# A change to a kernel

A Trainium2 kernel in raw Bass. Each change is traced through the code before it is run; then its result is given, and at the end why.

## The inputs

From the reference program:

~~~python
kernel_name = 'mk_prb_d2_jaxref_r8_1b3f9f'
~~~

The reference program's inputs, by name, type and shape:

~~~text
L0_attn_seq: float32 [4, 256, 256]
L0_attn_w_norm: float32 [256]
L0_attn_w_qkv: float32 [256, 6144]
L0_attn_w_out: float32 [2048, 256]
L0_attn_pm: float32 [2, 32, 16, 64]
L0_ffn_weight: float32 [256, 256]
L0_ffn_bias: float32 [256]
L0_ffn_ln_gamma: float32 [256]
L0_ffn_ln_beta: float32 [256]
L1_attn_w_qkv: float32 [2560, 256]
L1_attn_w_o: float32 [256, 2048]
L1_ffn_w_fc: float32 [1024, 256]
L1_ffn_w_proj: float32 [256, 1024]
~~~

## The kernel

This version passes the check below. Parts that the changes do not touch are left out, as marked.

~~~python
from contextlib import ExitStack
import numpy as np
import concourse.bass as bass
from concourse import mybir
F32 = mybir.dt.float32
F32R = mybir.dt.float32r
BF16 = mybir.dt.bfloat16
ALU = mybir.AluOpType
ACT = mybir.ActivationFunctionType
AX = mybir.AxisListType
P = 128
B, SEQ, DIM = 4, 256, 256
KC = DIM // P
H, DH = 32, 64
HKV = 4
HG = H // HKV
HC = H * DH // P
QKV1 = (H + 2 * HKV) * DH
FF = 4 * DIM
THETA = 10000.0
EPS_LN, EPS_BIT = 1e-5, 1e-6
EPS_RMS = float(np.finfo(np.float32).eps)
# ... lines 23 to 25 left out
RING = 6
ITS = B * HKV
UNITS = 6
C_ID, C_MASK, C_EVEN, C_ONE, C_QC, C_QS, C_KC, C_KS = (P * i for i in range(8))
C_ALL = 8 * P
def constants():
# ... lines 32 to 38 left out
    for t in range(2):
# ... lines 40 to 43 left out
        at = DH * t
        c[:, C_QC + at:C_QC + at + DH] = cc * np.float32(DH ** -0.5)
        c[:, C_QS + at:C_QS + at + DH] = ss * np.float32(DH ** -0.5)
        c[:, C_KC + at:C_KC + at + DH] = cc
# ... lines 48 to 57 stand in the diff
HI = {u: sum(w in ("qkvT", "yT1") for w, _ in ORDER[:n + 1]) for u, n in UNIT.items()}
def released(engine, n):
    return sum(RELEASES[what] == engine for what, _ in ORDER[:n + 1])
def build(nc, seq, w_qkv0, w_out0, pm, w_ffn0, bias0, w_qkv1, w_o1, w_fc, w_proj, vec, const, out):
    with ExitStack() as ctx:
        def sb(name, shape, dt=F32):
            return ctx.enter_context(nc.sbuf_tensor(name, shape, dt))
        def sem(name):
            return ctx.enter_context(nc.semaphore(name))
        bank = [ctx.enter_context(nc.psum_tensor(f"bank{i}", [P, 512], F32)) for i in range(8)]
        cst = sb("cst", [P, C_ALL])
        ident = cst[:, C_ID:C_ID + P]
        ident_b = sb("ident_b", [P, P], BF16)
        mask_b = sb("mask_b", [P, 4, P], BF16)
# ... lines 72 to 88 stand in the diff
        base = (nc.sbuf_base + 63) // 64 * 64
        ends = [0]
        def at(name, offset, shape, dt=F32):
# ... lines 92 to 97 stand in the diff
        projT = at("projT", 64 * K, [P, FF // P, DIM], F32R)
        woT = [at(f"woT_{w}", 72 * K + 16 * K * i, [P, HC, DIM], F32R) for i, w in enumerate(("hi", "lo"))]
        blk_v = at("blk_v", 72 * K, [P, HC * 68])
        small = at("small", 77 * K, [P, 4, 2 * H * B])
        probT0 = at("probT0", 81 * K, [2 * H + 1, B * P])
        xrT = at("xrT", 83 * K, [P, KC, B * P])
# ... lines 104 to 110 stand in the diff
        v = [at(f"v{i}", 111 * K + K // 2 * i, [P, 2, DH]) for i in range(2)]
        oT = [at(f"oT_{w}", 112 * K + 4 * K * i, [P, 4, SEQ], F32R) for i, w in enumerate(("hi", "lo"))]
        nat_qkv = at("nat_qkv", 120 * K, [P, QKV1 // P, DIM])
# ... lines 114 to 118 left out
        probT = [at(f"probT{i}", 146 * K + 2 * K * i, [P, 512]) for i in range(3)]
# ... lines 120 to 126 stand in the diff
        nat_fc = at("nat_fc", 180 * K, [P, FF // P, DIM])
        nat_o = at("nat_o", 172 * K, [P, 2, H * DH])
        nat_ffn0 = at("nat_ffn0", 172 * K, [P, 2, DIM])
        ffn0T = at("ffn0T", 174 * K, [P, KC, DIM], F32R)
# ... lines 131 to 137 stand in the diff
        s_dve, s_pool = sem("s_dve"), sem("s_pool")
        filled = sem("filled")
        rel = {"act": sem("rel_act"), "dve": sem("rel_dve")}
        full_done, x_hi = sem("full_done"), sem("x_hi")
        hi_done = sem("hi_done")
# ... lines 143 to 158 stand in the diff
        qn_done, kn_done = sem("qn_done"), sem("kn_done")
        s_full, s_max, s_exp, t_full, t_done, pv_done = (sem(n) for n in
                                                         ("s_full", "s_max", "s_exp", "t_full", "t_done", "pv_done"))
        rs_done, normed, oT_hi = sem("rs_done"), sem("normed"), sem("oT_hi")
        stored = sem("stored")
# ... lines 164 to 177 left out
            iteration(ITS - 1, 1, LAST)
# ... lines 179 to 187 stand in the diff
            for w in range(2):
                for d in range(2):
                    sp.dma_start(pmn[:, w, :, d, :], pm[w, :, 0:2, :]).then_inc(ld["pm"], 16)
            wq0_cols = w_qkv0.rearrange("(c p) n -> p c n", p=P)
            piece = H * DH // WQ0_PIECES
            for i in range(WQ0_PIECES):
                sp.dma_start(wq0[:, :, piece * i:piece * i + piece],
                             wq0_cols[:, :, piece * i:piece * i + piece]).then_inc(ld_wq0[i], 16)
# ... lines 196 to 208 stand in the diff
            sp.dma_start(out.rearrange("b (p e) d -> p b e d", e=2), x[:, :, :, :]).then_inc(stored, 16)
            sp.wait_ge(stored, 16)
        @block.scalar
        def _(act):
            act.dma_start(vecs[:, :, :], vec).then_inc(ld["vec"], 16)
            act.dma_start(m0[2 * H:2 * H + 1, :], bias0.rearrange("(a n) -> a n", a=1)).then_inc(ld["bias"], 16)
            def unit(what, j=0):
                n = UNIT[(what, j)]
                act.wait_ge(filled, n + 1)
                return bank[n % RING]
# ... lines 219 to 229 stand in the diff
                if j >= 4:
                    act.wait_ge(g_mm, j - 3)
                nc.scalar.activation(wq0T[:, j % 4, :], ps[:, :], ACT.Copy).then_inc(rel["act"], 1)
            act.wait_ge(ld["vec"], 16)
            for b in range(B):
# ... lines 235 to 239 left out
                for k in range(KC):
                    ins = nc.scalar.activation(xrT[:, k, P * b:P * b + P], ps[:, k, P:2 * P], ACT.Identity,
                                               scale=vecs[:, 2, k:k + 1])
                ins.then_inc(rel["act"], 1)
            ps = unit("ffn0T")
# ... lines 245 to 275 stand in the diff
                if what == "kT":
                    dst = kT[par][:, :, :]
                    src = bank[b][:, :].rearrange("p (s t) -> p s t", s=2)
# ... lines 279 to 283 left out
                nc.scalar.activation(dst, src, ACT.Copy).then_inc(free[b], 1)
            def gelu(t):
                act.wait_ge(f_fc, t + 1)
                for half in range(2):
                    ins = nc.scalar.activation(ffn_h[t][:, 512 * half:512 * half + 512],
# ... lines 289 to 315 stand in the diff
                n = it * UNITS + u
# ... lines 317 to 360 left out
            for c in range(2):
# ... lines 362 to 368 stand in the diff
            pool.wait_ge(zeroed, 3)
            pool.memset(neg_half[:, :], -0.5).then_inc(zeroed, 1)
            pool.wait_ge(zeroed, 4)
            def root(a, n):
                pool.wait_ge(root_in, n)
                pool.tensor_tensor(a, a, neg_half[:, 0:a.shape[1], 0:a.shape[2]], ALU.pow).then_inc(root_out, 1)
# ... lines 375 to 383 stand in the diff
                    ins = pool.tensor_copy(xb[s][:, :, :].rearrange("p (k c) t -> p k (c t)", k=KC),
                                           xT[s][:, :, bass.ds((it // HKV) * SEQ, SEQ)])
                ins.then_inc(xb_done, 1)
# ... lines 387 to 402 left out
            def keys(it, kind, n):
# ... lines 404 to 408 left out
                own(pool.tensor_tensor(k1, k1, k2, ALU.add), n + 3)
# ... lines 410 to 424 stand in the diff
                prepare(it, INNER, OWN * (it + 1), True)
            prepare(ITS - 2, INNER, OWN * (ITS - 1), False)
        @block.vector
        def _(dve):
            count = [0]
            def link(ins):
# ... lines 431 to 442 stand in the diff
                return bank[n % RING]
            def layer_stats(tiles):
                for t in tiles:
                    ins = dve.bn_stats(stats[:, t, :], x[:, t // 2, t % 2, :])
                link(ins)
# ... lines 448 to 454 stand in the diff
            dve.tensor_copy(ident_b[:, :], ident)
            for j in range(4):
                ins = dve.tensor_copy(mask_b[:, j, :], cst[:, C_MASK:C_MASK + P])
# ... lines 458 to 472 stand in the diff
                if t % 2:
                    ins.then_inc(y0_done, 1)
# ... lines 475 to 489 stand in the diff
                whole = yT_full[:, b, :].rearrange("p (k t) -> p k t", k=KC)
# ... lines 491 to 501 stand in the diff
            ins.then_inc(rel["dve"], 1)
            dve.wait_ge(rel["dve"], released("dve", UNIT[("score0", 0)]))
            pair = small[:, :, :].rearrange("p w (n j) -> p w n j", j=2)
            top = small[:, 2, 0:H * B]
# ... lines 506 to 511 left out
            link(dve.reciprocal(top, top))
# ... lines 513 to 520 stand in the diff
                dve.wait_ge(hi_done, HI[("qkvT", j)])
                dve.tensor_tensor(qkvT[1][:, :, at], ps[:, :].rearrange("p (k n) -> p k n", k=KC),
                                  qkvT[0][:, :, at].bitcast(F32), ALU.subtract).then_inc(rel["dve"], 1)
            def y1_lo(b):
                ps = unit("yT1", b)[:, :].rearrange("p (k e t) -> p k t e", k=KC, e=2)
                dve.wait_ge(hi_done, HI[("yT1", b)])
                for k in range(KC):
                    at = slice(SEQ * b, SEQ * b + SEQ)
                    ins = dve.tensor_tensor(xT[1][:, k, at].rearrange("p (t e) -> p t e", e=2), ps[:, k, :, :],
# ... lines 530 to 571 stand in the diff
                link(dve.bn_stats(fstat[:, t, 6:12], ffn_h[t][:, 512:1024]))
                link(dve.bn_aggr(fmv[:, t, :], fstat[:, t, :]))
                fm, fv = fmv[:, t, 0:1], fmv[:, t, 1:2]
                ask(ffac[:, t, 1:2], fv, EPS_BIT)
# ... lines 576 to 582 stand in the diff
                dve.wait_ge(f_hi, 2 * t + half + 1)
                dve.tensor_tensor(hT[t % 2][1][:, 4 * half:4 * half + 4, :], bank[4][:, :].rearrange("p (k n) -> p k n", k=4),
                                  hT[t % 2][0][:, 4 * half:4 * half + 4, :].bitcast(F32), ALU.subtract).then_inc(f_lo, 1)
            def ffn_add(t):
                dve.wait_ge(f_out, t + 1)
                dve.tensor_tensor(x[:, t // 2, t % 2, :], x[:, t // 2, t % 2, :], bank[5][:, 0:DIM],
                                  ALU.add).then_inc(f_add, 1)
# ... lines 590 to 604 left out
            def rope_kv(it, kind, par):
# ... lines 606 to 613 left out
                for s in range(2):
                    d = DH // 2
# ... lines 616 to 638 stand in the diff
                        rope_kv(-1, BEFORE, 0)
# ... lines 640 to 696 left out
        def _(pe):
            def ring(what, j=0):
                n = UNIT[(what, j)]
                if n >= RING:
                    engine = RELEASES[ORDER[n - RING][0]]
                    pe.wait_ge(rel[engine], released(engine, n - RING))
                return bank[n % RING]
            def transposes(ps, blocks):
                for j, a in enumerate(blocks):
                    ins = pe.transpose(ps[:, P * j:P * j + P], a, ident)
                return ins
            pe.wait_ge(ld["cst"], 16)
            ones = cst[:, C_ONE:C_ONE + P]
            pe.wait_ge(ld["pm"], 64)
            for w in range(2):
                for j in range(2):
                    col = (2 * w + j) * H
                    ins = pe.transpose(bank[6][:, col:col + H], pmn[:, w, j, :, :].rearrange("p a d -> p (a d)"), cst[0:H, C_ID:C_ID + H])
# ... lines 715 to 726 stand in the diff
                    pe.wait_ge(ld_wq0[j // 2], 16)
                ps = ring("wq0T", j)
                transposes(ps, [wq0[:, k, P * c:P * c + P] for c in (2 * j, 2 * j + 1) for k in range(KC)]).then_inc(filled, 1)
                if j == 1:
# ... lines 731 to 753 stand in the diff
                    ins = pe.matmul(ps[:, 2 * H * b:2 * H * b + 2 * H], xrT[:, k, P * b:P * b + P], g0[:, k, :],
                                    start=k == 0, stop=k == KC - 1)
            ins.then_inc(filled, 1)
# ... lines 757 to 762 stand in the diff
                ins = pe.transpose(ps[0:2 * H, P * b:P * b + P], small[:, 3, 2 * H * b:2 * H * b + 2 * H], ident)
            ins.then_inc(filled, 1)
# ... lines 765 to 771 stand in the diff
                for e in range(2):
# ... lines 773 to 775 left out
                    for k in range(KC):
                        for s in range(2):
                            col = SEQ * b + P * e
# ... lines 779 to 805 stand in the diff
                col = SEQ * (t // 2) + t % 2
# ... lines 807 to 814 left out
            def hidden_T(t, half):
                pe.wait_ge(f_y, t + 1)
                if t or half:
                    pe.wait_ge(f_lo, 2 * t + half)
                transposes(bank[4], [ffn_h[t][:, P * k:P * k + P] for k in range(4 * half, 4 * half + 4)]).then_inc(f_T, 1)
            def proj(t):
# ... lines 821 to 824 left out
                for k in range(FF // P):
                    for s in range(2):
                        ins = pe.matmul(bank[5][:, 0:DIM], hT[t % 2][s][:, k, :], projT[:, k, :],
# ... lines 828 to 838 stand in the diff
                if what == "q":
                    return w[:, k, bass.ds(g * (HG * DH), HG * DH)]
                kv = w[:, k, H * DH:QKV1].rearrange("p (w n) -> p w n", w=2)
# ... lines 842 to 865 left out
            def turn(what, it, kind):
# ... lines 867 to 871 left out
                else:
                    j = int(what[2])
                    c, h = j // 2, 4 * (j % 2)
                    pe.wait_ge(qn_done, it * 2 + 2 + c + 1)
# ... lines 876 to 901 stand in the diff
            def scores(it, u, par, kind):
# ... lines 903 to 1031 left out
~~~

## The check

Each version is built for the chip and then run in the instruction-level simulator with its race detector on. The run must end, and the outputs must be finite and agree with the reference within bounds. A version can fail by a data race, a semaphore race, a deadlock, NaN or inf, wrong values, a read of memory that it has not written, or a refusal by the build. The simulator fills memory that was never written with NaN and refuses most reads of bytes that still belong to an earlier tile.

## Change 1, to the kernel above

~~~diff
--- before.py
+++ after.py
@@ -48,10 +48,12 @@
         c[:, C_KS + at:C_KS + at + DH] = ss
     return c
 ORDER = ([("wq0T", j) for j in range(HC // 2)] + [("yT0", b) for b in range(B)]
-         + [("ffn0T", 0), ("score0", 0), ("probT0", 0)]
-         + [u for b in range(B) for u in (("out0", b), ("qkvT", 2 * b), ("qkvT", 2 * b + 1))]
-         + [("fcT", j) for j in range(FF // 256)] + [("yT1", 0), ("projT", 0), ("projT", 1), ("yT1", 1), ("projT", 2),
-                                                     ("projT", 3), ("yT1", 2), ("qkvT", 8), ("qkvT", 9), ("yT1", 3)])
+         + [("ffn0T", 0), ("score0", 0)] + [("fcT", j) for j in range(FF // 256)] + [("projT", j) for j in range(FF // 256)]
+         + [("probT0", 0)]
+         + [("out0", 0), ("qkvT", 0), ("qkvT", 1), ("out0", 1), ("qkvT", 2), ("out0", 2), ("qkvT", 3), ("yT1", 0),
+            ("out0", 3), ("qkvT", 4), ("yT1", 1), ("yT1", 2), ("yT1", 3)])
+RING_QKV = 5
+assert len(ORDER) % RING == 0
 UNIT = {key: n for n, key in enumerate(ORDER)}
 RELEASES = {"yT0": "act", "ffn0T": "act", "wq0T": "act", "score0": "dve", "qkvT": "dve", "probT0": "act",
             "out0": "dve", "fcT": "act", "projT": "act", "yT1": "dve"}
@@ -72,17 +74,16 @@
         x = sb("x", [P, B, 2, DIM])
         stats = sb("stats", [P, 8, 6])
         mv = sb("mv", [P, 8, 2])
-        tok = sb("tok", [P, 6, 8])
+        tok = sb("tok", [P, 5, 8])
         fstat = sb("fstat", [P, 8, 12])
         fmv = sb("fmv", [P, 8, 2])
         ffac = sb("ffac", [P, 8, 8])
         vecs = sb("vecs", [P, 3, KC])
-        neg_half = sb("neg_half", [P, 3, 8])
+        neg_half = sb("neg_half", [P, 2, 8])
         wsum = sb("wsum", [P, 4])
         wscale = sb("wscale", [P, 4])
         winv = sb("winv", [P, 4])
         neg_magic = sb("neg_magic", [P, 1])
-        blk_k = sb("blk_k", [P, HC, 2, 2])
         neg_max = [sb(f"neg_max{i}", [P, 16]) for i in range(2)]
         sums = [sb(f"sums{i}", [P, 16]) for i in range(2)]
         rsum = [sb(f"rsum{i}", [P, 16]) for i in range(2)]
@@ -92,6 +93,7 @@
             ends[0] = max(ends[0], offset + 4 * int(np.prod(shape[1:])))
             return nc.alloc_sbuf_tensor_at(name, shape, dt, offset=base + offset)
         K = 1024
+        y0 = at("y0", 0, [P, B, 2, DIM])
         qkvT = [at(f"qkvT_{w}", 20 * K * i, [P, KC, QKV1], F32R) for i, w in enumerate(("hi", "lo"))]
         xT = [at(f"xT_{w}", 40 * K + 8 * K * i, [P, KC, B * SEQ], F32R) for i, w in enumerate(("hi", "lo"))]
         fcT = at("fcT", 56 * K, [P, KC, FF], F32R)
@@ -104,7 +106,7 @@
         wout0 = at("wout0", 88 * K, [P, HC, DIM])
         wq0 = at("wq0", 104 * K, [P, KC, H * DH])
         y1 = at("y1", 104 * K, [P, B, 2, DIM])
-        ffn_h = [at(f"ffn_h{t}", k * K, [P, FF]) for t, k in enumerate((104, 108, 120, 124, 112, 116, 128, 132))]
+        ffn_h = [at(f"ffn_h{t}", k * K, [P, FF]) for t, k in enumerate((104, 112, 108, 116, 120, 124, 128, 132))]
         kT = [at(f"kT{i}", 104 * K + 2 * K * i, [P, 2, SEQ], F32R) for i in range(2)]
         k_nat = at("k_nat", 108 * K, [P, 2, 2, 2, DH])
         rope_k = at("rope_k", 110 * K, [P, 2, 2, DH])
@@ -120,7 +122,6 @@
         o_n = at("o_n", 152 * K, [P, 2, 512])
         yT_full = at("yT_full", 156 * K, [P, B, 512])
         q_nat = at("q_nat", 156 * K, [P, 2, HG, 2, DH])
-        y0 = at("y0", 164 * K, [P, B, 2, DIM])
         nat_proj = at("nat_proj", 164 * K, [P, 2, FF])
         rope_a = at("rope_a", 164 * K, [P, 2, 512])
         rope_b = at("rope_b", 168 * K, [P, 2, 512])
@@ -131,7 +132,9 @@
         pmn = at("pmn", 176 * K, [H, 2, 2, 2, DH])
         wq0T = at("wq0T", 140 * K, [P, 4, 512])
         m0 = at("m0", 148 * K, [2 * H + 1, DIM])
+        gT = at("gT", 149 * K, [2 * H, DIM])
         g0 = at("g0", 150 * K, [P, KC, 2 * H])
+        blk_k = at("blk_k", 151 * K, [P, HC * 68])
         assert base + ends[0] <= nc.sbuf_usable_end
         ld = {n: sem("ld_" + n) for n in ("x", "cst", "vec", "bias", "pm", "ffn0", "wout", "qkv", "o", "fc", "proj", "rope")}
         ld_wq0 = [sem(f"ld_wq0_{i}") for i in range(WQ0_PIECES)]
@@ -143,16 +146,16 @@
         root_in, root_out = sem("root_in"), sem("root_out")
         const_done = sem("const_done")
         y0_done, y1_done = sem("y0_done"), sem("y1_done")
-        sum0_in, sum0_out = sem("sum0_in"), sem("sum0_out")
-        sum1_in, sum1_out, inv1 = sem("sum1_in"), sem("sum1_out"), sem("inv1")
+        sum_in, sum_out = sem("sum_in"), sem("sum_out")
         tern0, tern_fc, tern_proj = sem("tern0"), sem("tern_fc"), sem("tern_proj")
         lo0_done = sem("lo0_done")
         zeroed, pm_full, blk_done = sem("zeroed"), sem("pm_full"), sem("blk_done")
+        gT_done, g_T = sem("gT_done"), sem("g_T")
         g_mm, g_done, m_full, m_done = sem("g_mm"), sem("g_done"), sem("m_full"), sem("m_done")
         e_in, e_out, prob0 = sem("e_in"), sem("e_out"), sem("prob0")
         f_fac, f_fc, f_gelu, f_norm, f_y, f_T, f_hi, f_lo, f_out, f_add = (
             sem("f_" + n) for n in ("fac", "fc", "gelu", "norm", "y", "T", "hi", "lo", "out", "add"))
-        wo_full, wo_hi, wo_lo = sem("wo_full"), sem("wo_hi"), sem("wo_lo")
+        sh_full, sh_hi, sh_lo = sem("sh_full"), sem("sh_hi"), sem("sh_lo")
         xb_done = sem("xb_done")
         full = {6: sem("full6"), 7: sem("full7")}
         free = {6: sem("free6"), 7: sem("free7")}
@@ -179,9 +182,18 @@
         def unit_heads(u):
             return (4, 4 * u, P) if u < 2 else (2, 2 * (u - 2), 2 * P)
         TILES = 8
-        WO_STEPS = {1: (0, 1), 2: (2, 3), 3: (4, 5), 4: (6, 7)}
-        PROJECT_STEPS = {5: ("q0", "q1"), 6: ("kv",)}
-        TURN_STEPS = {7: ("qT0", "qT1"), 8: ("qT2", "qT3"), 9: ("kT",)}
+        STEPS = TILES + 4
+        SHADE = [("qkvT", j) for j in range(RING_QKV, QKV1 // 256)] + [("woT", j) for j in range(HC // 2)]
+        SHADE_QKV = QKV1 // 256 - RING_QKV
+        SHADE_STEPS = {0: (0, 1), 1: (2, 3), 2: (4, 5), 3: (6, 7), 4: (8, 9), 5: (10, 11), 6: (12,)}
+        PROJECT_STEPS = {7: ("q0", "q1"), 8: ("kv",)}
+        TURN_STEPS = {9: ("qT0", "qT1"), 10: ("qT2", "qT3"), 11: ("kT",)}
+        def shade_places(n):
+            what, j = SHADE[n]
+            src = bank[6 + n % 2][:, :].rearrange("p (k n) -> p k n", k=2)
+            if what == "qkvT":
+                return [w[:, :, 256 * j:256 * j + 256] for w in qkvT], src
+            return [w[:, 2 * j:2 * j + 2, :] for w in woT], src
         @block.sync
         def _(sp):
             sp.dma_start(cst[:, 0:C_QC], const[:, 0:C_QC]).then_inc(ld["cst"], 16)
@@ -196,13 +208,12 @@
                 if i == 0:
                     sp.dma_start(x[:, :, :, :], seq.rearrange("b (p e) d -> p b e d", e=2)).then_inc(ld["x"], 16)
             sp.dma_start(nat_ffn0[:, :, :], w_ffn0.rearrange("(c p) i -> p c i", p=P)).then_inc(ld["ffn0"], 16)
+            sp.dma_start(nat_fc[:, :, :], w_fc.rearrange("(c p) n -> p c n", p=P)).then_inc(ld["fc"], 16)
+            sp.dma_start(nat_proj[:, :, :], w_proj.rearrange("(c p) n -> p c n", p=P)).then_inc(ld["proj"], 16)
             sp.dma_start(wout0[:, :, :], w_out0.rearrange("(c p) n -> p c n", p=P)).then_inc(ld["wout"], 16)
-            sp.dma_start(nat_fc[:, :, :], w_fc.rearrange("(c p) n -> p c n", p=P)).then_inc(ld["fc"], 16)
-            sp.wait_ge(filled, UNIT[("yT0", B - 1)] + 1)
-            sp.dma_start(nat_proj[:, :, :], w_proj.rearrange("(c p) n -> p c n", p=P)).then_inc(ld["proj"], 16)
             sp.dma_start(nat_qkv[:, :, :], w_qkv1.rearrange("(c p) n -> p c n", p=P)).then_inc(ld["qkv"], 16)
             sp.dma_start(cst[:, C_QC:C_ALL], const[:, C_QC:C_ALL]).then_inc(ld["rope"], 16)
-            sp.wait_ge(filled, UNIT[("fcT", 3)] + 1)
+            sp.wait_ge(filled, UNIT[("out0", B - 1)] + 1)
             sp.dma_start(nat_o[:, :, :], w_o1.rearrange("(c p) n -> p c n", p=P)).then_inc(ld["o"], 16)
             for b, w in ((7, "wo0"), (6, "wo1")):
                 sp.wait_ge(free[b], place(w, ITS, AFTER)[1] + 1)
@@ -219,11 +230,11 @@
             act.wait_ge(zeroed, 3)
             act.wait_ge(pm_full, 1)
             ps = bank[6][:, 0:4 * H].rearrange("p (w j c s) -> p w s c j", w=2, j=2, s=2)
-            bv = blk_v[:, :].rearrange("p (c n) -> p c n", n=68)
-            for s in range(2):
-                rows = slice(DH * s, DH * s + DH)
-                nc.scalar.activation(blk_k[rows, :, s, :], ps[rows, 0, s, :, :], ACT.Copy)
-                ins = nc.scalar.activation(bv[rows, :, 2 * s:2 * s + 2], ps[rows, 1, s, :, :], ACT.Copy)
+            for w, blk in enumerate((blk_k, blk_v)):
+                own = blk[:, :].rearrange("p (c n) -> p c n", n=68)
+                for s in range(2):
+                    rows = slice(DH * s, DH * s + DH)
+                    ins = nc.scalar.activation(own[rows, :, 2 * s:2 * s + 2], ps[rows, w, s, :, :], ACT.Copy)
             ins.then_inc(blk_done, 1)
             for j in range(HC // 2):
                 ps = unit("wq0T", j)
@@ -245,31 +256,38 @@
             act.wait_ge(const_done, 1)
             nc.scalar.activation(ffn0T[:, :, :], ps[:, :].rearrange("p (k n) -> p k n", k=KC),
                                  ACT.Identity, bias=neg_magic[:, 0:1]).then_inc(rel["act"], 1)
+            def fc_T(j):
+                ps = unit("fcT", j)
+                nc.scalar.activation(fcT[:, :, 256 * j:256 * j + 256], ps[:, :].rearrange("p (k n) -> p k n", k=KC),
+                                     ACT.Identity, bias=neg_magic[:, 0:1]).then_inc(rel["act"], 1)
+            fc_T(0)
+            fc_T(1)
             act.wait_ge(e_in, 1)
             nc.scalar.activation(small[:, 1, :], small[:, 0, :], ACT.Exp).then_inc(e_out, 1)
             def qkv_hi(j):
                 ps = unit("qkvT", j)
                 nc.scalar.activation(qkvT[0][:, :, 256 * j:256 * j + 256], ps[:, :].rearrange("p (k n) -> p k n", k=KC),
                                      ACT.Copy).then_inc(hi_done, 1)
-            ps = unit("probT0")
-            nc.scalar.activation(probT0[0:2 * H, :], ps[0:2 * H, :], ACT.Copy).then_inc(rel["act"], 1)
-            for what, j in ORDER[UNIT[("probT0", 0)] + 1:]:
-                if what == "qkvT":
-                    qkv_hi(j)
-                elif what == "fcT":
-                    ps = unit("fcT", j)
-                    nc.scalar.activation(fcT[:, :, 256 * j:256 * j + 256], ps[:, :].rearrange("p (k n) -> p k n", k=KC),
-                                         ACT.Identity, bias=neg_magic[:, 0:1]).then_inc(rel["act"], 1)
+            def y1_hi(b):
+                ps = unit("yT1", b)[:, :].rearrange("p (k e t) -> p k t e", k=KC, e=2)
+                for k in range(KC):
+                    ins = nc.scalar.activation(xT[0][:, k, SEQ * b:SEQ * b + SEQ].rearrange("p (t e) -> p t e", e=2),
+                                               ps[:, k, :, :], ACT.Copy)
+                ins.then_inc(hi_done, 1)
+            for what, j in ORDER[UNIT[("fcT", 2)]:UNIT[("yT1", 2)]]:
+                if what == "fcT":
+                    fc_T(j)
                 elif what == "projT":
                     ps = unit("projT", j)
                     nc.scalar.activation(projT[:, 2 * j:2 * j + 2, :], ps[:, :].rearrange("p (k n) -> p k n", k=2),
                                          ACT.Identity, bias=neg_magic[:, 0:1]).then_inc(rel["act"], 1)
+                elif what == "probT0":
+                    ps = unit("probT0")
+                    nc.scalar.activation(probT0[0:2 * H, :], ps[0:2 * H, :], ACT.Copy).then_inc(rel["act"], 1)
+                elif what == "qkvT":
+                    qkv_hi(j)
                 elif what == "yT1":
-                    ps = unit("yT1", j)[:, :].rearrange("p (k e t) -> p k t e", k=KC, e=2)
-                    for k in range(KC):
-                        ins = nc.scalar.activation(xT[0][:, k, SEQ * j:SEQ * j + SEQ].rearrange("p (t e) -> p t e", e=2),
-                                                   ps[:, k, :, :], ACT.Copy)
-                    ins.then_inc(hi_done, 1)
+                    y1_hi(j)
             def hi_lo_T(what, it, kind, par):
                 b, n = place(what, it, kind)
                 act.wait_ge(full[b], n + 1)
@@ -289,27 +307,30 @@
                                                bank[2 * (t % 2) + half][:, :], ACT.Gelu, scale=ffac[:, t, 0:1])
                 ins.then_inc(f_gelu, 1)
             def hidden_hi(t, half):
-                if t >= 0:
+                if 0 <= t < TILES:
                     act.wait_ge(f_T, 2 * t + half + 1)
                     nc.scalar.activation(hT[t % 2][0][:, 4 * half:4 * half + 4, :],
                                          bank[4][:, :].rearrange("p (k n) -> p k n", k=4),
                                          ACT.Copy).then_inc(f_hi, 1)
+            def hidden_y(t):
+                act.wait_ge(f_norm, t + 1)
+                nc.scalar.activation(ffn_h[t][:, :], ffn_h[t][:, :], ACT.Identity, bias=ffac[:, t, 4:5],
+                                     scale=ffac[:, t, 3:4]).then_inc(f_y, 1)
             act.wait_ge(f_fac, 1)
-            for step in range(TILES + 2):
+            for step in range(STEPS):
+                hidden_hi(step - 3, 0)
+                if 0 <= step - 2 < TILES:
+                    hidden_y(step - 2)
+                hidden_hi(step - 3, 1)
                 if step < TILES:
                     gelu(step)
-                hidden_hi(step - 2, 0)
-                t = step - 1
-                if 0 <= t < TILES:
-                    act.wait_ge(f_norm, t + 1)
-                    nc.scalar.activation(ffn_h[t][:, :], ffn_h[t][:, :], ACT.Identity, bias=ffac[:, t, 4:5],
-                                         scale=ffac[:, t, 3:4]).then_inc(f_y, 1)
-                hidden_hi(step - 2, 1)
-                if step in WO_STEPS:
-                    for j in WO_STEPS[step]:
-                        act.wait_ge(wo_full, j + 1)
-                        nc.scalar.activation(woT[0][:, 2 * j:2 * j + 2, :], bank[6 + j % 2][:, :].rearrange("p (k n) -> p k n", k=2),
-                                             ACT.Copy).then_inc(wo_hi, 1)
+                if step == 1:
+                    y1_hi(2)
+                    y1_hi(3)
+                for n in SHADE_STEPS.get(step, ()):
+                    act.wait_ge(sh_full, n + 1)
+                    dst, src = shade_places(n)
+                    nc.scalar.activation(dst[0], src, ACT.Copy).then_inc(sh_hi, 1)
                 for what in TURN_STEPS.get(step, ()):
                     hi_lo_T(what, -1, BEFORE, 0)
             def probs(it, u, par, kind):
@@ -362,7 +383,7 @@
                 heads_T(c, ITS, AFTER)
         @block.gpsimd
         def _(pool):
-            pool.memset(blk_k[:, :, :, :], 0.0).then_inc(zeroed, 1)
+            pool.memset(blk_k[:, :], 0.0).then_inc(zeroed, 1)
             pool.memset(blk_v[:, :], 0.0).then_inc(zeroed, 1)
             pool.wait_ge(zeroed, 2)
             pool.memset(probT0[2 * H:2 * H + 1, :], 1.0).then_inc(zeroed, 1)
@@ -375,9 +396,10 @@
             def own(ins, n):
                 ins.then_inc(s_pool, 1)
                 pool.wait_ge(s_pool, n)
-            root(tok[:, 0:3, :], 1)
+            root(tok[:, 0:1, :], 1)
+            root(tok[:, 4:5, :], 2)
             for b in range(B):
-                root(tok[:, 0:2, 2 * b:2 * b + 2], b + 2)
+                root(tok[:, 0:2, 2 * b:2 * b + 2], b + 3)
             OWN = 3
             def sequence(it):
                 for s in range(2):
@@ -410,15 +432,21 @@
                 for w in range(2):
                     ins = pool.tensor_tensor(k_nat[:, 1, :, w, :], k1, k_nat[:, 0, :, w, :], ALU.subtract)
                 ins.then_inc(kn_done, 1)
-            pool.wait_ge(rel["dve"], released("dve", len(ORDER) - 1))
-            sequence(0)
             def prepare(it, kind, n, more):
                 queries(it, kind, n)
                 keys(it, kind, n)
                 if more:
                     sequence(it + 2)
-            for t in range(TILES):
-                root(ffac[:, t:t + 1, 1:2], t + B + 2)
+            for step in range(TILES + 1):
+                for n in SHADE_STEPS.get(step, ()):
+                    pool.wait_ge(sh_hi, n + 1)
+                    dst, src = shade_places(n)
+                    pool.tensor_tensor(dst[1], src, dst[0].bitcast(F32), ALU.subtract).then_inc(sh_lo, 1)
+                if step >= 1:
+                    root(ffac[:, step - 1:step, 1:2], step + B + 2)
+                if step == 4:
+                    pool.wait_ge(rel["dve"], released("dve", UNIT[("yT1", 0)]))
+                    sequence(0)
             prepare(-1, BEFORE, 0, True)
             prepare(0, FIRST, OWN, True)
             with pool.Fori(1, ITS - 2) as it:
@@ -431,12 +459,8 @@
                 count[0] += 1
                 ins.then_inc(s_dve, 1)
                 dve.wait_ge(s_dve, count[0])
-            roots = [0]
             def ask(dst, src, eps):
-                roots[0] += 1
                 dve.tensor_scalar(dst, src, eps, None, ALU.add).then_inc(root_in, 1)
-            def rooted():
-                dve.wait_ge(root_out, roots[0])
             def unit(what, j=0):
                 n = UNIT[(what, j)]
                 dve.wait_ge(filled, n + 1)
@@ -448,7 +472,7 @@
                 for t in tiles:
                     ins = dve.bn_aggr(mv[:, t, :], stats[:, t, :])
                 link(ins)
-            r, c1, c2, ms, rc, f1 = (tok[:, i, :] for i in range(6))
+            r, c, ms, rc, f1 = (tok[:, i, :] for i in (0, 1, 2, 0, 4))
             mean, var = mv[:, :, 0], mv[:, :, 1]
             dve.memset(neg_magic[:, :], -MAGIC)
             dve.wait_ge(ld["cst"], 16)
@@ -458,15 +482,18 @@
             ins.then_inc(const_done, 1)
             dve.wait_ge(ld["x"], 16)
             layer_stats(range(8))
-            link(dve.tensor_scalar(r, var, EPS_LN, None, ALU.add))
-            link(dve.reciprocal(ms, r))
+            dve.tensor_scalar(rc, var, 1.0 + EPS_LN, EPS_LN * EPS_LN, ALU.mult, ALU.add).then_inc(root_in, 1)
+            link(dve.tensor_scalar(ms, var, EPS_LN, None, ALU.add))
+            link(dve.reciprocal(ms, ms))
             link(dve.tensor_tensor(ms, ms, var, ALU.mult))
-            dve.tensor_scalar(c1, ms, EPS_RMS, None, ALU.add)
-            ask(c2, ms, EPS_LN)
-            dve.wait_ge(ld["ffn0"], 16)
-            dve.tensor_reduce(wsum[:, 0:1], nat_ffn0[:, :, :], AX.XY, ALU.add, apply_absolute_value=True).then_inc(sum0_in, 1)
-            rooted()
-            link(dve.tensor_tensor(rc, r, c2, ALU.mult))
+            link(dve.tensor_scalar(c, ms, EPS_LN, None, ALU.add))
+            link(dve.reciprocal(c, c))
+            link(dve.tensor_scalar(ms, ms, EPS_RMS, None, ALU.add))
+            dve.tensor_tensor(f1, ms, c, ALU.mult).then_inc(root_in, 1)
+            for n, (name, w) in enumerate((("ffn0", nat_ffn0), ("fc", nat_fc))):
+                dve.wait_ge(ld[name], 16)
+                dve.tensor_reduce(wsum[:, n:n + 1], w[:, :, :], AX.XY, ALU.add, apply_absolute_value=True)
+            dve.wait_ge(root_out, 1)
             for t in range(8):
                 ins = dve.tensor_scalar(y0[:, t // 2, t % 2, :], x[:, t // 2, t % 2, :], mean[:, t:t + 1], rc[:, t:t + 1],
                                         ALU.subtract, ALU.mult)
@@ -475,15 +502,18 @@
             def ternary(w, inverse):
                 link(dve.tensor_scalar(w, w, inverse, 1.0, ALU.mult, ALU.min))
                 return dve.tensor_scalar(w, w, -1.0, MAGIC, ALU.max, ALU.add)
-            dve.wait_ge(sum0_out, 1)
-            link(dve.tensor_scalar(winv[:, 0:1], bank[7][:, 0:1], 1.0 / (DIM * DIM), 1e-5, ALU.mult, ALU.add))
-            link(dve.reciprocal(winv[:, 0:1], winv[:, 0:1]))
+            dve.wait_ge(g_mm, HC // 2)
+            dve.tensor_copy(gT[:, :], bank[6][0:2 * H, 0:DIM]).then_inc(gT_done, 1)
+            dve.wait_ge(ld["proj"], 16)
+            dve.tensor_reduce(wsum[:, 2:3], nat_proj[:, :, :], AX.XY, ALU.add, apply_absolute_value=True).then_inc(sum_in, 1)
+            dve.wait_ge(sum_out, 1)
+            dve.tensor_scalar(winv[:, 0:1], bank[7][:, 0:1], 1.0 / (DIM * DIM), 1e-5, ALU.mult, ALU.add)
+            link(dve.tensor_scalar(wscale[:, 1:3], bank[7][:, 1:3], 1.0 / (DIM * FF), None, ALU.mult))
+            link(dve.tensor_scalar(winv[:, 1:3], wscale[:, 1:3], EPS_BIT, None, ALU.add))
+            link(dve.reciprocal(winv[:, 0:3], winv[:, 0:3]))
+            dve.wait_ge(g_T, 1)
+            dve.tensor_copy(g0[:, :, :], bank[7][:, P:2 * P].rearrange("p (k n) -> p k n", k=KC)).then_inc(g_done, 1)
             ternary(nat_ffn0[:, :, :], winv[:, 0:1]).then_inc(tern0, 1)
-            link(dve.reciprocal(f1, c2))
-            link(dve.tensor_tensor(f1, f1, c1, ALU.mult))
-            link(dve.tensor_scalar(f1, f1, DH ** -0.5, None, ALU.mult))
-            dve.wait_ge(g_mm, HC // 2)
-            dve.tensor_copy(g0[:, :, :], bank[6][:, 0:2 * P].rearrange("p (k n) -> p k n", k=KC)[:, :, 0:2 * H]).then_inc(g_done, 1)
             for b in range(B):
                 dve.wait_ge(full_done, b + 1)
                 at = slice(SEQ * b, SEQ * b + SEQ)
@@ -491,11 +521,11 @@
                 dve.tensor_copy(xT[0][:, :, at], whole).then_inc(x_hi, 1)
                 dve.wait_ge(x_hi, b + 1)
                 dve.tensor_tensor(xT[1][:, :, at], whole, xT[0][:, :, at].bitcast(F32), ALU.subtract).then_inc(lo0_done, 1)
-            dve.wait_ge(ld["fc"], 16)
-            dve.tensor_reduce(wsum[:, 1:2], nat_fc[:, :, :], AX.XY, ALU.add, apply_absolute_value=True)
+            ternary(nat_fc[:, :, :], winv[:, 1:2]).then_inc(tern_fc, 1)
             dve.wait_ge(m_full, 1)
             dve.tensor_copy(m0[0:2 * H, :], bank[6][0:2 * H, 0:DIM]).then_inc(m_done, 1)
             ps = unit("score0")
+            dve.wait_ge(root_out, 2)
             for b in range(B):
                 at = slice(2 * H * b, 2 * H * b + 2 * H)
                 ins = dve.tensor_scalar(small[:, 3, at], ps[:, at], f1[:, 2 * b + 1:2 * b + 2], None, ALU.mult)
@@ -513,8 +543,7 @@
             for j in range(2):
                 ins = dve.tensor_tensor(pair[:, 3, :, j], pair[:, 1, :, j], top, ALU.mult)
             ins.then_inc(prob0, 1)
-            dve.wait_ge(ld["proj"], 16)
-            dve.tensor_reduce(wsum[:, 2:3], nat_proj[:, :, :], AX.XY, ALU.add, apply_absolute_value=True).then_inc(sum1_in, 1)
+            ternary(nat_proj[:, :, :], winv[:, 2:3]).then_inc(tern_proj, 1)
             def qkv_lo(j):
                 ps = unit("qkvT", j)
                 at = slice(256 * j, 256 * j + 256)
@@ -530,42 +559,35 @@
                                             xT[0][:, k, at].bitcast(F32).rearrange("p (t e) -> p t e", e=2), ALU.subtract)
                 ins.then_inc(rel["dve"], 1)
             def norm1(b):
-                rooted()
+                dve.wait_ge(root_out, b + 3)
                 for t in (2 * b, 2 * b + 1):
                     ins = dve.tensor_scalar(y1[:, b, t % 2, :], x[:, b, t % 2, :], mean[:, t:t + 1], r[:, t:t + 1],
                                             ALU.subtract, ALU.mult)
                 ins.then_inc(y1_done, 1)
-            for b in range(B):
-                ps = unit("out0", b)
-                dve.tensor_tensor(x[:, b, :, :], x[:, b, :, :], ps[:, :].rearrange("p (e n) -> p e n", e=2),
-                                  ALU.add).then_inc(rel["dve"], 1)
-                dve.wait_ge(rel["dve"], released("dve", UNIT[("out0", b)]))
-                layer_stats((2 * b, 2 * b + 1))
-                own = slice(2 * b, 2 * b + 2)
-                link(dve.tensor_scalar(r[:, own], var[:, own], EPS_LN, None, ALU.add))
-                link(dve.reciprocal(ms[:, own], r[:, own]))
-                link(dve.tensor_tensor(ms[:, own], ms[:, own], var[:, own], ALU.mult))
-                ask(c1[:, own], ms[:, own], EPS_BIT)
-                if b == 0:
-                    dve.wait_ge(sum1_out, 1)
-                    link(dve.tensor_scalar(wscale[:, 1:3], bank[7][:, 0:2], 1.0 / (DIM * FF), None, ALU.mult))
-                    link(dve.tensor_scalar(winv[:, 1:3], wscale[:, 1:3], EPS_BIT, None, ALU.add))
-                    link(dve.reciprocal(winv[:, 1:3], winv[:, 1:3]))
-                    ternary(nat_fc[:, :, :], winv[:, 1:2]).then_inc(tern_fc, 1)
-                if b == 1:
-                    ternary(nat_proj[:, :, :], winv[:, 2:3]).then_inc(tern_proj, 1)
-                qkv_lo(2 * b)
-                qkv_lo(2 * b + 1)
-                norm1(b)
+            for what, b in ORDER[UNIT[("out0", 0)]:UNIT[("yT1", 2)]]:
+                if what == "qkvT":
+                    qkv_lo(b)
+                elif what == "yT1":
+                    y1_lo(b)
+                else:
+                    ps = unit("out0", b)
+                    dve.tensor_tensor(x[:, b, :, :], x[:, b, :, :], ps[:, :].rearrange("p (e n) -> p e n", e=2),
+                                      ALU.add).then_inc(rel["dve"], 1)
+                    dve.wait_ge(rel["dve"], released("dve", UNIT[("out0", b)]))
+                    layer_stats((2 * b, 2 * b + 1))
+                    own = slice(2 * b, 2 * b + 2)
+                    link(dve.tensor_scalar(r[:, own], var[:, own], EPS_LN, None, ALU.add))
+                    link(dve.reciprocal(ms[:, own], r[:, own]))
+                    link(dve.tensor_tensor(ms[:, own], ms[:, own], var[:, own], ALU.mult))
+                    ask(c[:, own], ms[:, own], EPS_BIT)
+                    if b < B - 2:
+                        norm1(b)
+            norm1(B - 2)
+            norm1(B - 1)
             link(dve.reciprocal(f1, ms))
             link(dve.tensor_tensor(f1, f1, ms, ALU.mult))
-            link(dve.tensor_tensor(c1, c1, f1, ALU.mult))
-            dve.tensor_scalar(ffac[:, :, 0], c1, wscale[:, 1:2], None, ALU.mult).then_inc(f_fac, 1)
-            for what, j in ORDER[UNIT[("out0", B - 1)] + 3:]:
-                if what == "yT1":
-                    y1_lo(j)
-                if what == "qkvT":
-                    qkv_lo(j)
+            link(dve.tensor_tensor(c, c, f1, ALU.mult))
+            dve.tensor_scalar(ffac[:, :, 0], c, wscale[:, 1:2], None, ALU.mult).then_inc(f_fac, 1)
             def hidden_stats(t):
                 dve.wait_ge(f_gelu, t + 1)
                 dve.bn_stats(fstat[:, t, 0:6], ffn_h[t][:, 0:512])
@@ -576,7 +598,7 @@
                 link(dve.reciprocal(ffac[:, t, 2:3], fv))
                 link(dve.tensor_tensor(ffac[:, t, 2:3], ffac[:, t, 2:3], fv, ALU.mult))
             def hidden_factors(t):
-                rooted()
+                dve.wait_ge(root_out, t + B + 3)
                 link(dve.tensor_scalar(ffac[:, t, 3:4], ffac[:, t, 1:2], ffac[:, t, 2:3], wscale[:, 2:3], ALU.mult, ALU.mult))
                 dve.tensor_scalar(ffac[:, t, 4:5], ffac[:, t, 3:4], fmv[:, t, 0:1], -1.0, ALU.mult, ALU.mult).then_inc(f_norm, 1)
             def hidden_lo(t, half):
@@ -616,23 +638,22 @@
                     dve.tensor_tensor(rope_k[:, 1, :, d * s:d * s + d], kv[:, :, 0, d * (1 - s):d * (1 - s) + d],
                                       sin[:, :, s, :], ALU.mult)
                 dve.tensor_copy(v[par][:, :, :], kv[:, :, 1, :]).then_inc(free[b], 1)
-            for step in range(TILES + 3):
-                t = step - 2
-                if step < TILES:
-                    hidden_stats(step)
+            for step in range(STEPS):
+                t = step - 3
+                if step == 1:
+                    y1_lo(2)
+                    y1_lo(3)
                 if 0 <= t < TILES:
                     hidden_lo(t, 0)
-                if step < TILES:
-                    hidden_factors(step)
+                if 1 <= step <= TILES:
+                    hidden_stats(step - 1)
+                if 0 <= t < TILES:
+                    hidden_lo(t, 1)
+                if 1 <= step <= TILES:
+                    hidden_factors(step - 1)
                 if t >= 1:
                     ffn_add(t - 1)
-                if 0 <= t < TILES:
-                    hidden_lo(t, 1)
-                for j in WO_STEPS.get(step, ()):
-                    dve.wait_ge(wo_hi, j + 1)
-                    dve.tensor_tensor(woT[1][:, 2 * j:2 * j + 2, :], bank[6 + j % 2][:, :].rearrange("p (k n) -> p k n", k=2),
-                                      woT[0][:, 2 * j:2 * j + 2, :].bitcast(F32), ALU.subtract).then_inc(wo_lo, 1)
-                if step == 5:
+                if step == min(PROJECT_STEPS):
                     dve.wait_ge(ld["rope"], 16)
                 for what in PROJECT_STEPS.get(step, ()):
                     if what == "kv":
@@ -715,12 +736,9 @@
             ins.then_inc(pm_full, 1)
             def g_products(j):
                 pe.wait_ge(rel["act"], released("act", UNIT[("wq0T", j)]))
-                for i in range(2):
-                    c = 2 * j + i
-                    for k in range(KC):
-                        col = P * k + 4 * c
-                        ins = pe.matmul(bank[6][:, col:col + 4], wq0T[:, j % 4, 256 * i + P * k:256 * i + P * k + P],
-                                        blk_k[:, c, :, :].rearrange("p s j -> p (s j)"), start=True, stop=True)
+                for c in (2 * j, 2 * j + 1):
+                    ins = pe.matmul(bank[6][0:2 * H, 0:DIM], blk_k[:, 64 * c:64 * c + 64], wq0T[:, j % 4, DIM * (c % 2):DIM * (c % 2) + DIM],
+                                    start=c == 0, stop=c == HC - 1)
                 ins.then_inc(g_mm, 1)
             for j in range(HC // 2):
                 if j % 2 == 0:
@@ -731,23 +749,27 @@
                     pe.wait_ge(blk_done, 1)
                 if j >= 1:
                     g_products(j - 1)
-            pe.wait_ge(sum0_in, 1)
-            pe.matmul(bank[7][:, 0:1], ones, wsum[:, 0:1], start=True, stop=True).then_inc(sum0_out, 1)
             g_products(HC // 2 - 1)
             for b in range(B):
                 ps = ring("yT0", b)
                 pe.wait_ge(y0_done, b + 1)
                 transposes(ps, [y0[:, b, e, P * k:P * k + P] for k in range(KC) for e in range(2)]).then_inc(filled, 1)
-            ps = ring("ffn0T")
-            pe.wait_ge(tern0, 1)
-            transposes(ps, [nat_ffn0[:, o, P * k:P * k + P] for k in range(KC) for o in range(2)]).then_inc(filled, 1)
+            pe.wait_ge(gT_done, 1)
+            for k in range(KC):
+                ins = pe.transpose(bank[7][:, P + 2 * H * k:P + 2 * H * k + 2 * H], gT[:, P * k:P * k + P], cst[0:2 * H, C_ID:C_ID + 2 * H])
+            ins.then_inc(g_T, 1)
+            pe.wait_ge(sum_in, 1)
+            pe.matmul(bank[7][:, 0:3], ones, wsum[:, 0:3], start=True, stop=True).then_inc(sum_out, 1)
             pe.wait_ge(ld["wout"], 16)
-            pe.wait_ge(g_done, 1)
             for c in range(HC):
                 ins = pe.matmul(bank[6][0:2 * H, 0:DIM], blk_v[:, 64 * c:64 * c + 64], wout0[:, c, :],
                                 start=c == 0, stop=c == HC - 1)
             ins.then_inc(m_full, 1)
+            ps = ring("ffn0T")
+            pe.wait_ge(tern0, 1)
+            transposes(ps, [nat_ffn0[:, o, P * k:P * k + P] for k in range(KC) for o in range(2)]).then_inc(filled, 1)
             ps = ring("score0")
+            pe.wait_ge(g_done, 1)
             pe.wait_ge(rel["act"], released("act", UNIT[("yT0", B - 1)]))
             for b in range(B):
                 for k in range(KC):
@@ -757,6 +779,14 @@
             def qkv_T(j):
                 ps = ring("qkvT", j)
                 transposes(ps, [nat_qkv[:, c, P * k:P * k + P] for k in range(KC) for c in (2 * j, 2 * j + 1)]).then_inc(filled, 1)
+            for j in range(FF // 256):
+                ps = ring("fcT", j)
+                pe.wait_ge(tern_fc, 1)
+                transposes(ps, [nat_fc[:, c, P * k:P * k + P] for k in range(KC) for c in (2 * j, 2 * j + 1)]).then_inc(filled, 1)
+            for j in range(FF // 256):
+                ps = ring("projT", j)
+                pe.wait_ge(tern_proj, 1)
+                transposes(ps, [nat_proj[:, k, P * c:P * c + P] for c in (2 * j, 2 * j + 1) for k in range(2)]).then_inc(filled, 1)
             ps = ring("probT0")
             pe.wait_ge(prob0, 1)
             for b in range(B):
@@ -765,7 +795,7 @@
             pe.wait_ge(m_done, 1)
             pe.wait_ge(lo0_done, B)
             pe.wait_ge(ld["bias"], 16)
-            for b in range(B):
+            def out_0(b):
                 ps = ring("out0", b)
                 if b == 0:
                     pe.wait_ge(rel["act"], released("act", UNIT[("probT0", 0)]))
@@ -779,27 +809,18 @@
                             ins = pe.matmul(o, xT[s][:, k, col:col + P], ffn0T[:, k, :], start=False,
                                             stop=k == KC - 1 and s == 1)
                 ins.then_inc(filled, 1)
-                if b == 0:
-                    pe.wait_ge(sum1_in, 1)
-                    pe.matmul(bank[7][:, 0:2], ones, wsum[:, 1:3], start=True, stop=True).then_inc(sum1_out, 1)
+            def y1_T(b):
+                ps = ring("yT1", b)
+                pe.wait_ge(y1_done, b + 1)
+                transposes(ps, [y1[:, b, e, P * k:P * k + P] for k in range(KC) for e in range(2)]).then_inc(filled, 1)
+            for what, j in ORDER[UNIT[("out0", 0)]:UNIT[("yT1", 2)]]:
+                if what == "out0":
+                    out_0(j)
+                elif what == "qkvT":
                     pe.wait_ge(ld["qkv"], 16)
-                qkv_T(2 * b)
-                qkv_T(2 * b + 1)
-            for what, j in ORDER[UNIT[("out0", B - 1)] + 3:]:
-                if what == "qkvT":
                     qkv_T(j)
-                if what == "fcT":
-                    ps = ring("fcT", j)
-                    pe.wait_ge(tern_fc, 1)
-                    transposes(ps, [nat_fc[:, c, P * k:P * k + P] for k in range(KC) for c in (2 * j, 2 * j + 1)]).then_inc(filled, 1)
-                if what == "projT":
-                    ps = ring("projT", j)
-                    pe.wait_ge(tern_proj, 1)
-                    transposes(ps, [nat_proj[:, k, P * c:P * c + P] for c in (2 * j, 2 * j + 1) for k in range(2)]).then_inc(filled, 1)
-                if what == "yT1":
-                    ps = ring("yT1", j)
-                    pe.wait_ge(y1_done, j + 1)
-                    transposes(ps, [y1[:, j, e, P * k:P * k + P] for k in range(KC) for e in range(2)]).then_inc(filled, 1)
+                else:
+                    y1_T(j)
             def fc(t):
                 if t >= 2:
                     pe.wait_ge(f_gelu, t - 1)
@@ -828,11 +849,16 @@
                                         start=n == 0, stop=n == 2 * FF // P - 1)
                         n += 1
                 ins.then_inc(f_out, 1)
-            def w_o_T(j):
-                if j >= 2:
-                    pe.wait_ge(wo_lo, j - 1)
-                transposes(bank[6 + j % 2], [nat_o[:, k, P * c:P * c + P] for c in (2 * j, 2 * j + 1) for k in range(2)]
-                           ).then_inc(wo_full, 1)
+            def shade_T(n):
+                if n >= 2:
+                    pe.wait_ge(sh_lo, n - 1)
+                what, j = SHADE[n]
+                if what == "qkvT":
+                    blocks = [nat_qkv[:, c, P * k:P * k + P] for k in range(KC) for c in (2 * j, 2 * j + 1)]
+                else:
+                    pe.wait_ge(ld["o"], 16)
+                    blocks = [nat_o[:, k, P * c:P * c + P] for c in (2 * j, 2 * j + 1) for k in range(2)]
+                transposes(bank[6 + n % 2], blocks).then_inc(sh_full, 1)
             W = [(0, 0), (1, 0), (0, 1)]
             def group_cols(w, k, it, what):
                 g = (it + 1) % HKV
@@ -876,26 +902,29 @@
                     blocks = [q_nat[:, c, h + i, :, :].rearrange("p s d -> p (s d)") for i in range(4)]
                 transposes(bank[b], blocks).then_inc(full[b], 1)
             pe.wait_ge(rel["act"], released("act", len(ORDER) - 1))
-            pe.wait_ge(rel["dve"], released("dve", len(ORDER) - 1))
-            for step in range(TILES + 3):
-                t = step - 2
+            pe.wait_ge(rel["dve"], released("dve", UNIT[("yT1", 1)]))
+            for step in range(STEPS):
+                t = step - 3
+                if t == 0:
+                    pe.wait_ge(rel["dve"], released("dve", len(ORDER) - 1))
+                if 0 <= t < TILES:
+                    hidden_T(t, 0)
                 if step < TILES:
                     fc(step)
                 if 0 <= t < TILES:
-                    hidden_T(t, 0)
+                    hidden_T(t, 1)
                 if t >= 1:
                     proj(t - 1)
-                if 0 <= t < TILES:
-                    hidden_T(t, 1)
-                if step in WO_STEPS:
-                    pe.wait_ge(ld["o"], 16)
-                    for j in WO_STEPS[step]:
-                        w_o_T(j)
+                if step == 1:
+                    y1_T(2)
+                    y1_T(3)
+                for n in SHADE_STEPS.get(step, ()):
+                    shade_T(n)
                 for what in PROJECT_STEPS.get(step, ()):
                     if what == "kv":
                         project_kv(-1, BEFORE)
                     else:
-                        pe.wait_ge(wo_lo, 8)
+                        pe.wait_ge(sh_lo, len(SHADE))
                         project_q(int(what[1]), -1, BEFORE)
                 for what in TURN_STEPS.get(step, ()):
                     turn(what, -1, BEFORE)
~~~

### Trace

1. Hunks in order, what each alters.
- `ORDER`: fcT and projT move before probT0; `RING_QKV = 5`; an assert on the length.
- `tok` 5 rows, `neg_half` 2 rows, `blk_k` leaves the plain tensors.
- `y0` moves to offset 0 (over `qkvT_hi`), `ffn_h` offsets are permuted, `gT` is added at 149 K, `blk_k` at 151 K.
- Semaphores `sum_in/out`, `gT_done`, `g_T`, `sh_full/hi/lo` replace the `sum0/sum1/wo` ones.
- `SHADE`, `SHADE_STEPS`, `shade_places`: banks 6 and 7, `qkvT` chunks 5 to 9 and `woT` 0 to 7.
- SP: load order. ACT: blk copies, evacuation order, 12 FFN steps, shade hi halves.
- Pool: flat memset, new root rows, a step loop with shade lo halves.
- DVE: one-root rc, one sum matmul, `gT`, reordered y1 work, shifted steps.
- PE: `g_products` transposed, `g_T`, sums, `shade_T`, step shifts.

2. The assert on `ORDER`. HC = 32*64/128 = 16, so wq0T has 8; yT0 4; ffn0T and score0 2; fcT 4; projT 4; probT0 1; the last list 13. The sum is 36 and 36 % 6 = 0. QKV1 = 40*64 = 2560, so there are 10 qkvT chunks: 0 to 4 in the ring and 5 to 9 in `SHADE`. `SHADE` has 5 + 8 = 13 entries, and `SHADE_STEPS` lists 0 to 12. These counts agree.

3. New places. `blk_k` takes 16*68*4 = 4352 bytes, 151 K to 155.25 K, below `yT_full` at 156 K. `gT` takes 1 K, 149 to 150 K, after `m0` (148 to 149 K) and before `g0`. `y0` takes 8 K at 0; its first overwriter is `qkv_hi(0)`, which waits for `filled` of ("qkvT", 0). PE fills that after all yT0 transposes, its readers. `nat_proj` at 164 K takes 2*1024*4 = 8 K, ending at 172 K where `nat_ffn0` starts. The old holder `y0` has left, so dropping the SP wait is consistent. No overlap is found here.

4. `ffn_h` and `y1`. `y1` is 104 to 112 K. Tile 0 (104 K) covers batches 0 and 1; tile 2 (108 K) covers batches 2 and 3. Does `gelu(2)` overwrite y1 before the last transposes? ACT runs `y1_hi(2)` and `y1_hi(3)` in step 1, each waiting on `filled`, and `gelu(2)` only in step 2. `gelu(5)` writes 120 K inside `nat_qkv`; by step 5 ACT has waited `sh_full` for n = 4 (step 2), after the last qkv transpose. Both close.

5. `g_products`. `blk_k[:, 64 * c:64 * c + 64]` for c = 0, 7, 15 starts at 0, 448, 960; the nonzero columns 68c to 68c+3 sit at 4c inside the window. Block c-1 starts at 4c-68, below zero, and ends there; block c+1 starts at 4c+68, beyond 63. The result [64, 256] accumulates with `start=c == 0` to `stop=c == 15`, all in bank 6. DVE reads it after `dve.wait_ge(g_mm, HC // 2)` = 8. PE writes bank 6 again only after `pe.wait_ge(gT_done, 1)`. This is sound.

6. Bank 7. The transposes write columns 128 to 255 and raise `g_T`; then the sum matmul writes columns 0:3 with `start=True`. The Trainium skill's PSUM page states that such a matmul clears bits, not data, so the transposed g survives. DVE first reads after `sum_out`, which follows both on PE, and waits `g_T` too. PE's next write to bank 7 is `shade_T(1)` in FFN step 0, after `pe.wait_ge(rel["dve"], ...)` that DVE reaches later than `g0`. No collision.

7. Roots. `root_in`: rc gives 1, f1 gives 2, four asks give 3 to 6, hidden tiles give 7 to 14. Pool: `root(tok[:, 0:1, :], 1)`, `root(tok[:, 4:5, :], 2)`, `b + 3` = 3..6, and `step + B + 2` with step 1 → 7, step 8 → 14. DVE waits 1, 2, `b + 3`, and `t + B + 3` = 7..14. `neg_half` needs two rows at most. The counts match.

8. Order of the middle loop. PE: `y1_T(0)` needs `y1_done` 1, from `norm1(0)` inside DVE's out0 trip 0. `y1_T(1)` needs 2, from trip 1. Batches 2 and 3 are normalised after the loop, and PE asks for them in step 1. PE enters step 0 with `released("dve", UNIT[("yT1", 1)])`, which does not need the step-1 units. No cycle is seen.

9. Shade work on Pool. The new lines are:
`pool.wait_ge(sh_hi, n + 1)`
`dst, src = shade_places(n)`
`pool.tensor_tensor(dst[1], src, dst[0].bitcast(F32), ALU.subtract).then_inc(sh_lo, 1)`
and `src = bank[6 + n % 2][:, :].rearrange(...)`. What memory is `bank`? `bank = [... nc.psum_tensor(f"bank{i}", [P, 512], F32) ...]`, so src is PSUM. For n = 0 this is bank 6, for n = 6 bank 6, for n = 12 bank 6; odd n give bank 7. Each of the 13 subtractions gives the Pool engine a PSUM input. In the code before, the corresponding subtraction for `woT` ran as `dve.tensor_tensor(... bank[6 + j % 2] ...)`.

10. Is there a way for Pool to read those bytes legally? The skill's PSUM page says GpSimd has no PSUM read or write port and that an op there with a PSUM operand fails the back end's verifier ("GPSIMD Instructions cannot access PSUM"). The access is not conditional: the Python loop emits `SHADE_STEPS.get(step, ())` for steps 0 to 6 at build time. The `Fori` and other printed Pool work use SBUF operands only (`xb`, `xT`, `k_nat`, `ffac`, `tok`). Nothing copies the bank to SBUF first: ACT writes `dst[0]`, the rounded hi half, and the residual needs the raw bank. The illegality stands.

11. Remaining places. Semaphore handoff of shade: PE waits `sh_lo` n-1 before reusing a bank, ACT `sh_full` n+1, Pool `sh_hi` n+1; for n = 2 the value is 1, the release of bank 6 by n = 0. That protocol is ordered. Pool's `sequence(0)` waits for yT1 0, released by DVE after `hi_done`, so batch 0 is written in both halves. `project_q` now waits `sh_lo` 13, all shades, which Pool issues by step 6 without needing step 7 of PE. Pool's step 6 also needs the root of tile 5, supplied by DVE step 6. No cycle appears.

12. Weighing. Ordering, counts, aliases and the accumulation group all hold in the printed lines. The one fault is certain on every schedule and is met before any simulation: thirteen GpSimd `tensor_tensor` instructions with `src` in PSUM banks 6 and 7. The forecast is that the build refuses the kernel on an operand the engine cannot reach.

Verdict before the run: the build refuses it (chance of passing: 3 in 100).

### Result

The version was refused by the build.

~~~text
ValueError: I-649 (InstTensorTensor): ins[0], tensor 'bank6', is in PSUM, which the Pool engine (nc.gpsimd) cannot read or write, and the compiler refuses it. Issue this instruction on nc.vector or nc.scalar, or give it a tensor in SBUF
  line 1058, in kernel: build(nc, *args)
  line 384, in build: @block.gpsimd
  line 444, in _: pool.tensor_tensor(dst[1], src, dst[0].bitcast(F32), ALU.subtract).then_inc(sh_lo, 1)
~~~

## Trying a fix

Steps 9 and 10 found it: 'bank6' as ins[0] at line 444 is Pool's `shade_places` source. DVE must subtract, beside its other residuals. Separately, the DVE rewrite drops `DH ** -0.5` from `f1`, making layer-0 scores 8 times too large; DH under the -0.5 power restores it.

~~~diff
--- before.py
+++ after.py
@@ -439,8 +439,4 @@
                     sequence(it + 2)
             for step in range(TILES + 1):
-                for n in SHADE_STEPS.get(step, ()):
-                    pool.wait_ge(sh_hi, n + 1)
-                    dst, src = shade_places(n)
-                    pool.tensor_tensor(dst[1], src, dst[0].bitcast(F32), ALU.subtract).then_inc(sh_lo, 1)
                 if step >= 1:
                     root(ffac[:, step - 1:step, 1:2], step + B + 2)
@@ -489,5 +485,5 @@
             link(dve.tensor_scalar(c, ms, EPS_LN, None, ALU.add))
             link(dve.reciprocal(c, c))
-            link(dve.tensor_scalar(ms, ms, EPS_RMS, None, ALU.add))
+            link(dve.tensor_scalar(ms, ms, EPS_RMS, float(DH), ALU.add, ALU.mult))
             dve.tensor_tensor(f1, ms, c, ALU.mult).then_inc(root_in, 1)
             for n, (name, w) in enumerate((("ffn0", nat_ffn0), ("fc", nat_fc))):
@@ -654,4 +650,8 @@
                 if t >= 1:
                     ffn_add(t - 1)
+                for n in SHADE_STEPS.get(step, ()):
+                    dve.wait_ge(sh_hi, n + 1)
+                    dst, src = shade_places(n)
+                    dve.tensor_tensor(dst[1], src, dst[0].bitcast(F32), ALU.subtract).then_inc(sh_lo, 1)
                 if step == min(PROJECT_STEPS):
                     dve.wait_ge(ld["rope"], 16)
~~~

DVE can read both banks, and `sh_lo` still counts 13. Each shade transpose waits at most for residuals of the preceding FFN step, so no cycle appears. Pool loses its `sh_hi` waits before `sequence(0)`, but its root request in step 4 follows DVE's residuals through step 3. The restored factor matches the old score algebra. The remaining risk lies in left-out placements and in races that the build refusal hid. Chance of passing: 77 in 100.

The patched version passed the check.

The pass bears out that the PSUM operand was the fault. The hunk on `f1` was never tested alone, so its need is not proven, and nothing ran on a chip. The patch cures the illegal read but gives up the overlap of Pool's subtractions with DVE. "DVE must subtract" is false: ACT could copy the raw bank to an SBUF buffer for Pool, as the message's "give it a tensor in SBUF" allows; whether the layout has room for one rests partly on left-out lines.

## Why change 1 failed

The deciding rule is stated by the message and by the Trainium skill's PSUM page: GpSimd can neither read nor write PSUM. Before the change the subtractions for `woT` and for the ring's `qkvT` units ran on the Vector engine, which may read PSUM, each with one PSUM input and one SBUF input.

On a chip. The build refuses this version, so no program exists and nothing reaches a chip.

The trace in hindsight. Steps 9 and 10 decided it. Step 4's "`gelu(5)` writes 120 K" is false: the new offsets put tile 4 at 120 K and tile 5 at 124 K, so `gelu(4)` in step 4 is the first to enter `nat_qkv`. The conclusion survives, because ACT has waited `sh_full` for n = 4 in step 2. Step 12 was right that the PSUM fault is certain, but its "The one fault" is false by the printed arithmetic. The first change removed `link(dve.tensor_scalar(f1, f1, DH ** -0.5, None, ALU.mult))`, and no changed line supplies the 64 ** -0.5 = 0.125, so the layer-0 scores grow by 8 against the version before. The patched version puts 64 under the power of -0.5 and restores it; whether the check would have failed without it was not run. Step 7 counted the roots without checking the scale. The order found sound in steps 4, 6 and 8 held in the patched version's run; step 11's handoff ran with DVE in Pool's place.

To carry over. When a change moves an instruction to GpSimd, resolve each operand through its helper to the allocation and check that none is PSUM. When it also fuses a scalar chain, account for every factor in the removed lines.
